# A change to a kernel

A Trainium2 kernel in raw Bass. Each change is traced through the code before it is run; then its result is given, and at the end why.

## The inputs

The reference program's inputs, by name, type and shape:

~~~text
L0_attn_x: float32 [8, 1024, 128]
L0_attn_ln_w: float32 [128]
L0_attn_ln_b: float32 [128]
L0_attn_in_proj_w: float32 [128, 800]
L0_attn_conv_w: float32 [512, 4]
L0_attn_conv_b: float32 [512]
L0_attn_dt_bias: float32 [32]
L0_attn_A_log: float32 [32]
L0_attn_D_skip: float32 [32]
L0_attn_rms_w: float32 [256]
L0_attn_out_proj_w: float32 [256, 128]
L0_attn_mlp_w1: float32 [128, 512]
L0_attn_mlp_b1: float32 [512]
L0_attn_mlp_w2: float32 [512, 128]
L0_attn_mlp_b2: float32 [128]
L0_ffn_Wr: float32 [128, 8]
L0_ffn_br: float32 [8]
L0_ffn_W1: float32 [8, 128, 512]
L0_ffn_b1: float32 [8, 512]
L0_ffn_W2: float32 [8, 512, 128]
L0_ffn_b2: float32 [8, 128]
~~~

## The kernel

This version passes the check below. Parts that the changes do not touch are left out, as marked.

~~~python
from contextlib import ExitStack
import concourse.bass as bass
from concourse import mybir
F32 = mybir.dt.float32
BF16 = mybir.dt.bfloat16
I32 = mybir.dt.int32
U32 = mybir.dt.uint32
ALU = mybir.AluOpType
ACT = mybir.ActivationFunctionType
AX = mybir.AxisListType
P = 128
SEQS, LEN, D = 8, 1024, 128
STEPS = LEN // P
TILES = SEQS * STEPS
TOKENS = SEQS * LEN
# ... lines 16 to 20 left out
CHUNK = 64
# ... lines 22 to 30 left out
COLS = SLOTS // P
FILLS = 2 * TOKENS // (8 * P)
ROWLEN = D + 2
STEEP = 2.0 ** 100
FAR = 65536.0
def need(eng, sem, t, back=0):
    value = t + 1 - back
    if not isinstance(value, int) or value > 0:
        eng.wait_ge(sem, value)
carrier = [None]
def need_apart(eng, sem, t, back=0):
    need(eng, sem, t, back)
# ... lines 43 to 60 left out
def build(nc, x, ln_w, ln_b, in_proj_w, conv_w, conv_b, dt_bias, A_log, D_skip, rms_w, out_proj_w,
          mlp_w1, mlp_b1, mlp_w2, mlp_b2, Wr, br, W1, b1, W2, b2, out):
    table = nc.dram_tensor("token_rows", (TOKENS, ROWLEN), F32, kind="Internal").ap()
    choice = nc.dram_tensor("choice_rows", (2 * TOKENS, D), F32, kind="Internal").ap()
    decays = nc.dram_tensor("decay_rows", (2, P, TILES * HEADS), F32, kind="Internal").ap()
    with ExitStack() as ctx:
        ctx.enter_context(nc.allow_non_contiguous_dma(reason="columns of a few hundred biases, one element a partition"))
        def sb(name, shape, dt=F32):
            return ctx.enter_context(nc.sbuf_tensor(name, shape, dt))
        stage_sems = []
        carrier[0] = nc.alloc_semaphore(name="carrier")
        def sem(name):
            s = nc.alloc_semaphore(name=name)
            stage_sems.append(s)
            return s
# ... lines 76 to 83 left out
        eps = sb("eps", [P, 1])
# ... lines 85 to 107 left out
        is_other, is_first = (sb(n, [P, COLS]) for n in ("is_other", "is_first"))
# ... lines 109 to 111 left out
        x1 = arena[:, 0:TILES * D].rearrange("p (t d) -> p t d", d=D)
        arena2 = sb("arena2", [P, TILES * ROWLEN])
# ... lines 114 to 116 left out
        arena3 = sb("arena3", [P, TILES * D])
# ... lines 118 to 125 left out
        with ExitStack() as st:
            st.callback(stage_over)
            def sbt(name, shape, dt=F32):
                return st.enter_context(nc.sbuf_tensor(name, shape, dt))
            def pst(name, shape):
                return st.enter_context(nc.psum_tensor(name, shape, F32))
            ONACT = 2
            QUARTERS = STEPS // 2
            QT = TILES // QUARTERS
# ... lines 135 to 137 left out
            xall = sbt("n_x", [P, TILES, D])
            hn = sbt("n_hn", [P, 2, SEQS, D])
            hc = sbt("n_hc", [P, SEQS - ONACT, D])
            stats = sbt("n_stats", [P, TILES, 6])
            sd2, scale2, sd1, shift2 = (sbt("n_" + n, [P, TILES]) for n in ("sd2", "scale2", "sd1", "shift2"))
# ... lines 143 to 154 left out
            s_x = [sem(f"n_x{g}") for g in range(STEPS)]
            (loaded, s_first, s_zrow, s_mask, s_ident, s_ones, s_masks, s_eps, s_stat, s_agg, s_root, s_sc, s_sh, s_hna, s_hc, s_hnp,
             s_turn, s_aff, s_halo, s_raw, s_raws, s_back, s_rawr, s_min, s_exp, s_ln, s_a, s_neg, s_dt, s_da, s_pc, s_post, s_pre,
             s_pg, s_gap, s_fin, s_all, s_fold) = (
                 sem("n_" + n) for n in (
                     "loaded", "first", "zrow", "mask", "ident", "ones", "masks", "eps", "stat", "agg", "root", "sc", "sh", "hna", "hc",
# ... lines 161 to 163 left out
            block = st.enter_context(nc.Block())
            def group(g):
                return slice(SEQS * g, SEQS * (g + 1))
# ... lines 167 to 171 left out
            def _(sp):
                for g in range(STEPS):
                    sp.dma_start(xall[:, group(g), :], x_v[g]).then_inc(s_x[g], 16)
# ... lines 175 to 187 left out
                assert len(loads) == LOADS
                for dst, src in loads:
                    sp.dma_start(dst, src).then_inc(loaded, 16)
                zeros = choice.rearrange("(n p r) d -> n p (r d)", p=P, r=8)
                sp.wait_ge(s_zrow, 1)
                for n in range(2 * TOKENS // (8 * P)):
                    sp.dma_start(zeros[n], zrow[:, :]).then_inc(filled, 16)
                sp.wait_ge(loaded, 16 * LOADS)
                need(sp, s_dt, QUARTERS - 1)
                sp.dma_start(decays[0], flat_all(dt)).then_inc(spilled, 16)
                need(sp, s_da, QUARTERS - 1)
                sp.dma_start(decays[1], flat_all(da)).then_inc(spilled, 16)
            @block.gpsimd
            def _(g_):
                g_.memset(ones[:, :], 1.0).then_inc(s_ones, 1)
                g_.memset(eps[:, :], EPS).then_inc(s_eps, 1)
# ... lines 204 to 209 left out
                g_.memset(xT[:, 0:SEQS, 0:HALO], 0.0).then_inc(s_halo, 1)
                n = 6
                g_.wait_ge(s_mask, n)
                def keep(ap, base, step, chan, cmp=ALU.is_ge, fill=0.0):
                    nonlocal n
                    g_.affine_select(out=ap, in_=ap, compare_op=cmp, fill=fill, base=base,
                                     pattern=[[step, ap.shape[-1]]], channel_multiplier=chan).then_inc(s_mask, 1)
# ... lines 217 to 220 left out
                for q in range(4):
                    part = centre[:, 32 * q:32 * q + 32]
                    if q % 2:
                        keep(part, 32 * q, 1, -1)
                        keep(part, -32 * q, 0, 1)
                    else:
                        keep(part, -32 * q - 1, -1, 1)
                        keep(part, 32 * q + 31, 0, -1)
                g_.sem_inc(s_masks, 1)
                def apply(g):
                    t = slice(SEQS * g + ONACT, SEQS * (g + 1))
                    wide = [P, SEQS - ONACT, D]
# ... lines 233 to 238 left out
                    g_.tensor_tensor(hn[:, g % 2, ONACT:SEQS, :], hc[:, :, :], scale2[:, t].unsqueeze(2).broadcast_to(wide),
# ... lines 240 to 243 left out
                for g in range(STEPS):
# ... lines 245 to 247 left out
                for c in range(P // CHUNK):
                    part = causal[:, CHUNK * c:CHUNK * (c + 1)]
                    keep(part, CHUNK * c, 1, -1)
                    keep(part, -CHUNK * c, 0, 1)
                halo(STEPS - 3)
                halo(STEPS - 2)
            @block.tensor
            def _(pe):
# ... lines 256 to 258 left out
                def turn(g):
# ... lines 260 to 262 left out
                    for b in range(SEQS):
# ... lines 264 to 279 left out
                def sums(q):
                    need(pe, s_da, q)
                    if q >= 2:
                        need(pe, s_aff, STEPS - 1)
                    pe.matmul(pC[q], centre[:, :], flat(da, q), start=True, stop=True).then_inc(s_pc, 1)
                def gaps(h):
                    c0, c1, c2 = 2 * QC * h, 2 * QC * h + QC, 2 * QC * h + 2 * QC
                    da_all = flat_all(da)
                    def rows_of(r, a0, a1, bank, at, first):
                        r = slice(32 * r, 32 * (r + 1))
# ... lines 290 to 309 left out
                for g in range(STEPS):
# ... lines 311 to 327 left out
            def _(a):
# ... lines 329 to 333 left out
                assert len(first) == FIRST
# ... lines 335 to 337 left out
                a.activation(warm[:, :], eps[:, :], ACT.Sqrt, bias=eps2[:, 0:1])
                def root(g):
                    need(a, s_agg, g)
                    a.activation(sd2[:, group(g)], mv[:, group(g), 1], ACT.Sqrt, bias=eps2[:, 0:1], scale=1.0 + EPS).then_inc(s_root, 1)
                def apply(g):
                    need(a, s_sh, g)
                    need(a, s_turn, g, 2)
                    for b in range(ONACT):
                        t = SEQS * g + b
                        i = a.activation(hn[:, g % 2, b, :], xall[:, t, :], ACT.Identity, bias=shift2[:, t:t + 1], scale=scale2[:, t:t + 1])
                    i.then_inc(s_hna, 1)
                def affine(g):
                    need(a, s_turn, g)
                    for h in range(2):
                        t = SEQS * g + 4 * h
                        i = a.activation(xT[:, t:t + 4, HALO:XBLK], pT[g % 2][:, h, :].rearrange("p (t c) -> p t c", c=P),
                                         ACT.Identity, bias=lnb[:, 0:1], scale=lnw[:, 0:1])
# ... lines 355 to 362 left out
                def ln(q):
                    need(a, s_exp, q)
                    a.activation(flat(work, q), flat(work, q), ACT.Ln, bias=1.0).then_inc(s_ln, 1)
                def powers(q):
                    need(a, s_pc, q)
                    a.activation(flat(pre, q), pC[q], ACT.Exp, scale=-1.0).then_inc(s_pre, 1)
                    a.activation(flat(post, q), pC[q], ACT.Exp).then_inc(s_post, 1)
                for g in range(STEPS):
# ... lines 371 to 379 left out
                apply(STEPS - 1)
                affine(STEPS - 2)
                kept(QUARTERS - 2)
                a.activation(sd1[:, :], mv[:, :, 1], ACT.Sqrt, bias=eps[:, 0:1]).then_inc(s_root, 1)
# ... lines 384 to 386 left out
                affine(STEPS - 1)
# ... lines 388 to 399 left out
            def _(v):
                def statistics(g):
                    v.wait_ge(s_x[g], 16)
                    for b in range(SEQS):
                        i = v.bn_stats(stats[:, SEQS * g + b, :], xall[:, SEQS * g + b, :])
                    i.then_inc(s_stat, 1)
                def moments(g):
                    need(v, s_stat, g)
                    for b in range(SEQS):
                        i = v.bn_aggr(mv[:, SEQS * g + b, :], stats[:, SEQS * g + b, :])
                    i.then_inc(s_agg, 1)
                def invert(g):
                    need(v, s_root, g)
                    v.reciprocal(scale2[:, group(g)], sd2[:, group(g)]).then_inc(s_sc, 1)
                def shift(g):
                    need(v, s_sc, g)
                    need(v, s_agg, g)
                    v.scalar_tensor_tensor(out=shift2[:, group(g)], in0=mv[:, group(g), 0], scalar=-1.0, in1=scale2[:, group(g)],
                                           op0=ALU.mult, op1=ALU.mult).then_inc(s_sh, 1)
# ... lines 419 to 436 left out
                for g in range(STEPS):
# ... lines 438 to 441 left out
                    if g >= 1:
                        shift(g - 1)
# ... lines 444 to 448 left out
                invert(STEPS - 1)
                shift(STEPS - 1)
# ... lines 451 to 453 left out
                need(v, s_root, STEPS)
                v.reciprocal(rstd[:, :], sd1[:, :]).then_inc(s_all, 1)
# ... lines 456 to 469 left out
        with ExitStack() as st:
            st.callback(stage_over)
            G2 = 2
            PAIRS = TILES // G2
            W = G2 * P
            WI = G2 * INNER
            BACK = SEQS // G2
            def sbt(name, shape, dt=F32):
                return st.enter_context(nc.sbuf_tensor(name, shape, dt))
            def pst(name, shape=[P, 512]):
                return st.enter_context(nc.psum_tensor(name, shape, F32))
# ... lines 481 to 488 left out
            state = sbt("s_state", [P, SEQS, INNER])
# ... lines 490 to 505 left out
            (s_z0, s_ptx, s_ptb, s_xt, s_bt, s_bs, s_cs, s_pg, s_gm, s_xa, s_dx, s_ps, s_sa, s_ua, s_sb, s_st, s_py, s_y1,
             s_y2, s_pz, s_zs, s_yg, s_sq, s_pyt, s_yt, s_po, s_o) = (sem("s_" + n) for n in (
                 "zero", "ptx", "ptb", "xt", "bt", "bs", "cs", "pg", "gm", "xa", "dx", "ps", "sa", "ua", "sb", "st", "py", "y1",
                 "y2", "pz", "zs", "yg", "sq", "pyt", "yt", "po", "o"))
            s_u, s_tap0, s_tap1, s_tap2, s_tap3 = ([sem(f"s_{n}{m}") for m in range(4)] for n in ("u", "ta", "tb", "tc", "td"))
            s_tap = [s_tap0, s_tap1, s_tap2, s_tap3]
            s_far, s_ext, s_inv, s_all, s_row = (sem("s_" + n) for n in ("far", "ext", "inv", "all", "row"))
            s_xf, s_mr, s_mm = (sem("s_" + n) for n in ("xfirst", "mr", "mm"))
            block = st.enter_context(nc.Block())
# ... lines 515 to 531 left out
            def _(sp):
                sp.dma_start(x_first[:, :, :], x.rearrange("b (s p) d -> s p b d", p=P)[0]).then_inc(s_xf, 16)
            @block.gpsimd
            def _(g):
                def carry_a(p):
                    need(g, s_py, p, 3)
                    need(g, s_ua, p, 3)
                    need(g, s_st, p, BACK)
                    g.tensor_tensor(heads(sa[:, p % 3, :]), heads(mine(p)), spread(gapA, p), ALU.mult).then_inc(s_sa, 1)
                def scale(p):
# ... lines 542 to 563 left out
                staged([(1, carry_a), (1, scale), (3, gated), (1, skip)])
            @block.tensor
            def _(pe):
# ... lines 567 to 589 left out
                def gram(p):
# ... lines 591 to 593 left out
                    for t in range(G2):
                        r = slice(P * t, P * (t + 1))
# ... lines 596 to 602 left out
                def states(p):
                    need(pe, s_bt, p)
                    need(pe, s_xa, p)
                    need(pe, s_st, p, 1)
                    for t in range(G2):
                        for c in range(2):
                            r = slice(CHUNK * c, CHUNK * (c + 1))
# ... lines 610 to 612 left out
                def outputs(p):
                    need(pe, s_gm, p)
                    need(pe, s_y1, p, 1)
                    for t in range(G2):
                        n = slice(INNER * t, INNER * (t + 1))
# ... lines 618 to 621 left out
                    for t in range(G2):
                        n = slice(INNER * t, INNER * (t + 1))
                        for c, carried in enumerate((sa[:, p % 3, n], sB[:, p % 2, n])):
                            r = slice(CHUNK * c, CHUNK * (c + 1))
# ... lines 626 to 647 left out
            def _(a):
                def first_tap(m):
                    def stage(p):
# ... lines 651 to 658 left out
                        a.activation(by_tile(cv[:, p % 2, m, :]), columns(m)[:, :, 0:P], ACT.Identity,
                                     bias=tap_b[:, m:m + 1], scale=tap_w[:, m, 0:1]).then_inc(s_tap[0][m], 1)
# ... lines 661 to 696 left out
                def residual_first(p):
# ... lines 698 to 703 left out
                    for i in range(2):
                        t = 2 * q + i
                        a.activation(res[:, q, i, :], x_first[:, t, :], ACT.Identity, bias=minus_m[:, t:t + 1], scale=rstd[:, t:t + 1])
# ... lines 707 to 709 left out
            def _(v):
# ... lines 711 to 732 left out
                def add_b(p):
                    need(v, s_sb, p)
                    v.tensor_tensor(mine(p), sB[:, p % 2, :], pS[1][:, 0:WI], ALU.add).then_inc(s_st, 1)
# ... lines 736 to 739 left out
                def extremes_of(p):
                    if 4 <= p < 12:
                        k = p - 4
                        part = post[:, TILES // 4 * (k // 2):TILES // 4 * (k // 2 + 1), :].rearrange("p t h -> p (t h)")
                        v.tensor_reduce(extremes[:, 4 * (k % 2) + k // 2:4 * (k % 2) + k // 2 + 1], part, AX.X,
# ... lines 745 to 749 left out
                    if p == 15:
                        v.wait_ge(s_ext, 2)
                        v.reciprocal(inverse[:, :], extreme[:, 1:2]).then_inc(s_inv, 1)
# ... lines 753 to 764 left out
        with nc.If(is_steep > 0):
            with ExitStack() as st:
                st.callback(stage_over)
                def sbt(name, shape, dt=F32):
                    return st.enter_context(nc.sbuf_tensor(name, shape, dt))
                def pst(name, shape=[P, 512]):
                    return st.enter_context(nc.psum_tensor(name, shape, F32))
# ... lines 772 to 780 left out
                state = sbt("g_state", [P, SEQS, INNER])
# ... lines 782 to 784 left out
                (s_masks, s_const, s_done, s_u, s_tap, s_xs, s_b, s_c, s_z, s_pz, s_ptr, s_xt, s_bt, s_da, s_sums, s_exp, s_pg,
                 s_g, s_xd, s_xr, s_dx, s_ud, s_pd, s_ed, s_w, s_py, s_pi, s_ps, s_dec, s_ya, s_yb, s_yc, s_yg, s_pyt, s_yt,
                 s_po) = (sem("g_" + n) for n in (
                     "masks", "const", "done", "u", "tap", "xs", "b", "c", "z", "pz", "ptr", "xt", "bt", "da", "sums", "exp", "pg",
                     "g", "xd", "xr", "dx", "ud", "pd", "ed", "w", "py", "pi", "ps", "dec", "ya", "yb", "yc", "yg", "pyt", "yt",
                     "po"))
                s_dts = sem("g_dts")
                block = st.enter_context(nc.Block())
# ... lines 793 to 801 left out
                def _(sp):
                    sp.wait_ge(spilled, 32)
                    sp.dma_start(dts.rearrange("p t h -> p (t h)"), decays[0]).then_inc(s_dts, 16)
                    sp.dma_start(das.rearrange("p t h -> p (t h)"), decays[1]).then_inc(s_dts, 16)
                @block.gpsimd
                def _(g):
# ... lines 808 to 810 left out
                    g.affine_select(out=upto[:, :], in_=upto[:, :], compare_op=ALU.is_ge, fill=0.0, base=0,
                                    pattern=[[1, P]], channel_multiplier=-1).then_inc(s_masks, 1)
                    g.affine_select(out=after[:, :], in_=after[:, :], compare_op=ALU.is_ge, fill=0.0, base=-1,
                                    pattern=[[-1, P]], channel_multiplier=1).then_inc(s_masks, 1)
                @block.tensor
                def _(pe):
                    pe.wait_ge(s_masks, 4)
                    with pe.Fori(0, TILES) as t:
# ... lines 819 to 848 left out
                        pe.matmul(pS[:, 0:INNER], cs[:, :], at_tile(state, t & (SEQS - 1)), start=True, stop=True).then_inc(s_pi, 1)
# ... lines 850 to 861 left out
                def _(a):
                    with a.Fori(0, TILES) as t:
                        need(a, s_u, t)
                        for m in range(4):
                            i = a.activation(cv[:, m, :], pU[m // 2][:, XBLK * (m % 2):XBLK * (m % 2) + P], ACT.Identity,
                                             bias=tap_b[:, m:m + 1], scale=tap_w[:, m, 0:1])
# ... lines 868 to 889 left out
                def _(v):
# ... lines 891 to 895 left out
                    with v.Fori(0, TILES) as t:
# ... lines 897 to 928 left out
                        mine = at_tile(state, t & (SEQS - 1))
# ... lines 930 to 933 left out
        with ExitStack() as st:
            st.callback(stage_over)
            NB, G = 4, 2
            GROUPS, N = TILES // G, G * P
            def sbt(name, shape, dt=F32):
                return st.enter_context(nc.sbuf_tensor(name, shape, dt))
            def pst(name, shape=[P, 512]):
                return st.enter_context(nc.psum_tensor(name, shape, F32))
            root_y, sd_y = (sbt("m_" + n, [P, TILES]) for n in ("rooty", "sdy"))
# ... lines 943 to 946 left out
            sd = sbt("m_sd", [P, 3, NB, G])
            rs = sbt("m_rs", [P, 3, NB, G])
# ... lines 949 to 958 left out
            s_x = [sem(f"m_x{k}") for k in range(2)]
            (s_r, s_res, s_h0, s_h0b, s_pT, s_hT, s_ph, s_h1a, s_h1b, s_pm, s_at, s_un, s_x1, s_xl, s_keep, s_px, s_xlT, s_pl,
             s_lg, s_hn) = (sem("m_" + n) for n in (
                 "r", "res", "h0", "h0b", "pT", "hT", "ph", "h1a", "h1b", "pm", "at", "un", "xone", "xl", "keep", "px",
                 "xlT", "pl", "lg", "hn"))
            s_ph2 = sem("m_ph2")
            s_extra2 = sem("m_extra2")
            s_st = [sem(f"m_st{i}") for i in range(3)]
            s_var = [sem(f"m_var{i}") for i in range(3)]
            s_sd = [sem(f"m_sd{i}") for i in range(3)]
            s_rs = [sem(f"m_rs{i}") for i in range(3)]
            x_v = x.rearrange("b (s p) d -> s p b d", p=P)
            block = st.enter_context(nc.Block())
            def skewed8(eng, stages):
                skewed(eng, GROUPS, 8, 16, stages)
            @block.sync
            def _(sp):
                for k in range(2):
                    sp.dma_start(rows[:, bass.ds(SEQS * k, SEQS), 0:D], x_v[k]).then_inc(s_x[k], 16)
                with sp.Fori(1, STEPS // 2) as j:
                    for k in range(2):
                        sp.wait_ge(s_x[k], 16 * j)
                        sp.dma_start(rows[:, bass.ds(2 * SEQS * j + SEQS * k, SEQS), 0:D],
# ... lines 982 to 985 left out
            def _(g_):
# ... lines 987 to 990 left out
                def add_x(g, m):
                    need_apart(g_, s_un, g)
                    g_.tensor_tensor(tiles(x1, g), rows[:, bass.ds(G * g, G), 0:D], un[:, m % NB], ALU.add).then_inc(s_x1, 1)
# ... lines 994 to 998 left out
            def _(a):
                def root(n):
                    def stage(g, m):
                        k = m % NB
                        need(a, s_var[n], g)
                        need(a, s_rs[n], g, NB)
                        a.activation(sd[:, n, k], mv[:, n, k, :, 1], ACT.Sqrt, bias=eps[:, 0:1]).then_inc(s_sd[n], 1)
                    return stage
                def centre_x(g, m):
# ... lines 1008 to 1011 left out
                    for i in range(G):
                        t = bass.ds(G * g + i, 1)
                        ins = a.activation(res[:, m % NB, i, :], rows[:, t, 0:D].rearrange("p a d -> p (a d)"), ACT.Identity, bias=minus_m[:, t], scale=rstd[:, t])
                    ins.then_inc(s_res, 1)
                def turned(g, m):
                    need(a, s_pT, g)
                    need(a, s_ph, g, NB)
                    a.activation(hT[:, m % NB, :], pT[:, 0:N], ACT.Identity, bias=lnb[:, 0:1], scale=lnw[:, 0:1]).then_inc(s_hT, 1)
                def relus(g, m):
                    need(a, s_pm, g, NB)
                    for half_, (ready, done) in enumerate(((s_ph, s_h1a), (s_ph2, s_h1b))):
                        need(a, ready, g)
                        for c in range(2 * half_, 2 * half_ + 2):
                            ins = a.activation(h1[:, m % NB, c, :], pH[half_][:, N * (c % 2):N * (c % 2 + 1)], ACT.Relu,
                                               bias=b1_col[:, c:c + 1])
# ... lines 1027 to 1031 left out
                a.activation(sd_y[:, :], ssq[:, :], ACT.Sqrt, bias=eps[:, 0:1], scale=1.0 / INNER).then_inc(s_extra2, 1)
                skewed8(a, [(0, centre_x), (1, root(0)), (7, root(1)), (10, root(2)), (3, turned), (12, turned_xl), (4, relus)])
            @block.vector
            def _(v):
                def x1_of(g):
                    return lambda i: x1[:, bass.ds(G * g + i, 1), :].rearrange("p a d -> p (a d)")
                def statistics(n, of):
                    def stage(g, m):
                        need(v, s_rs[n], g, NB)
                        need(v, (s_h0, s_at, s_x1)[n], g)
                        for i in range(G):
                            ins = v.bn_stats(stats[:, n, m % NB, i, :], of(g, m % NB)(i))
                        ins.then_inc(s_st[n], 1)
                    return stage
                def moments(n):
                    def stage(g, m):
                        need_apart(v, s_st[n], g)
                        for i in range(G):
                            ins = v.bn_aggr(mv[:, n, m % NB, i, :], stats[:, n, m % NB, i, :])
                        ins.then_inc(s_var[n], 1)
                    return stage
                def normed(n, dst, src, k, done):
                    for i in range(G):
                        ins = v.tensor_scalar(dst[:, k, i, :], src(i), mv[:, n, k, i, 0:1], rs[:, n, k, i:i + 1],
# ... lines 1056 to 1073 left out
                def apply0(g, m):
                    need(v, s_rs[0], g)
# ... lines 1076 to 1082 left out
                def apply1(g, m):
                    need(v, s_rs[1], g)
                    need(v, s_x1, g, NB)
                    normed(1, un, of_at(g, m % NB), m % NB, s_un)
                def apply2(g, m):
                    need(v, s_rs[2], g)
# ... lines 1089 to 1095 left out
                def invert(n):
                    def stage(g, m):
                        need(v, s_sd[n], g)
                        v.reciprocal(rs[:, n, m % NB], sd[:, n, m % NB]).then_inc(s_rs[n], 1)
                    return stage
                v.wait_ge(s_extra2, 1)
                v.reciprocal(root_y[:, :], sd_y[:, :]).then_inc(s_r, 1)
# ... lines 1103 to 1146 left out
        with ExitStack() as st:
            st.callback(stage_over)
            def sbt(name, shape, dt=F32):
                return st.enter_context(nc.sbuf_tensor(name, shape, dt))
            def pst(name, shape=[P, 512]):
                return st.enter_context(nc.psum_tensor(name, shape, F32))
            E = EXPERTS
            pr, eq, w, gt_, f1, f2, gates, selq = (sbt("r_" + n, [P, TILES, E]) for n in (
                "pr", "eq", "w", "gt", "f1", "f2", "gates", "selq"))
            rev = sbt("r_rev", [P, E])
            mx, sm, m1, m2, wm = (sbt("r_" + n, [P, TILES]) for n in ("mx", "sm", "m1", "m2", "wm"))
            slot, part_i = (sbt("r_" + n, [P, TILES], I32) for n in ("slot", "part"))
            col_of, lane_of, high = (sbt("r_" + n, [P, 2 * TILES, 2], BF16) for n in ("col", "lane", "high"))
# ... lines 1160 to 1162 left out
            SETS = 2 * TILES // SET
# ... lines 1164 to 1166 left out
            acc, vals, vacant = sbt("r_acc", [P, 2, COLS]), sbt("r_vals", [P, COLS]), sbt("r_vacant", [P, COLS])
            pL = pst("r_pL")
            s_hot, s_mm, s_rows = sem("r_hot"), sem("r_mm"), sem("r_rows")
            s_here, s_high, s_low, s_bits = (sem("r_" + n) for n in ("here", "high", "low", "bits"))
# ... lines 1171 to 1181 left out
            base = sbt("r_base", [P, 1])
# ... lines 1183 to 1185 left out
            s_c, s_v, s_ex, s_exp, s_q, s_pg, s_tot, s_end, s_off, s_pos, s_pi, s_go = (
                sem("r_" + n) for n in ("c", "v", "ex", "exp", "q", "pg", "tot", "end", "off", "pos", "pi", "go"))
            s_digit, s_cand, s_later, s_found, s_cnt_v, s_cnt_a, s_hi, s_low_i, s_lo, s_fine = (
                sem("r_" + n) for n in ("digit", "cand", "later", "found", "cnt_v", "cnt_a", "hi", "low_i", "lo", "fine"))
            LOW = 7
            COARSE, FINE = 10, 4
            ROUNDS = COARSE + FINE
            unit = [1.0] * COARSE + [2.0 ** -LOW] * FINE
            step = [5.0 ** (COARSE - 1 - i) for i in range(COARSE)] + [5.0 ** (FINE - 1 - i) * 2.0 ** -LOW for i in range(FINE)]
            start_of = [(step[i], 2 * step[i], unit[i] / 2 - 3 * step[i], unit[i] / 2 - 4 * step[i]) for i in range(ROUNDS)]
            starts = sbt("r_starts", [P, ROUNDS, 4])
            moves = sbt("r_moves", [P, ROUNDS, 4])
            block = st.enter_context(nc.Block())
# ... lines 1199 to 1212 left out
            def over_e(ap):
                return ap.unsqueeze(2).broadcast_to([P, TILES, E])
            def by_chunk(ap, q):
                return ap.rearrange("p (h q b) e -> p q e b h", h=2, q=4)[:, q]
            @block.gpsimd
            def _(g):
                g.memset(full[:, :], 1.0).then_inc(s_c, 1)
# ... lines 1220 to 1226 stand in the diff
                g.iota(own[:, :], [[0, 1]], base=0, channel_multiplier=1, allow_small_or_imprecise_dtypes=True).then_inc(s_c, 1)
                g.memset(base[:, :], -1.0).then_inc(s_c, 1)
                g.wait_ge(s_c, 5)
                n = 5
                se = same_e[:, :].rearrange("p (e c) -> p e c", c=16)
                for b_, s_, m_ in ((0, -16, 1), (15, 16, -1)):
                    g.affine_select(out=se, in_=se, compare_op=ALU.is_ge, fill=0.0, base=b_, pattern=[[s_, E], [0, 16]],
                                    channel_multiplier=m_).then_inc(s_c, 1)
                    n += 1
                    g.wait_ge(s_c, n)
                g.affine_select(out=before[:, :], in_=same_e[:, :], compare_op=ALU.is_ge, fill=0.0, base=-1,
                                pattern=[[1, P]], channel_multiplier=-1).then_inc(s_c, 1)
                for e in range(1, E):
                    g.affine_select(out=base[:, :], in_=base[:, :], compare_op=ALU.is_ge, fill=REGION * e - 1.0,
                                    base=16 * e - 1, pattern=[[0, 1]], channel_multiplier=-1).then_inc(s_c, 1)
                    g.wait_ge(s_c, n + 1 + e)
                g.memset(enough[:, 0:2], float(CAP))
                g.memset(enough[:, 2:4], float(2 * CAP - TOKENS))
                for i in range(ROUNDS):
                    for o in range(4):
                        g.memset(starts[:, i, o:o + 1], start_of[i][o])
                    g.memset(moves[:, i, 0:2], step[i])
                    ins = g.memset(moves[:, i, 2:4], -step[i])
# ... lines 1250 to 1256 stand in the diff
                sp.wait_ge(s_rows, 16 * STEPS)
            @block.scalar
            def _(a):
                a.wait_ge(s_ex, 1)
                a.activation(pr[:, :, :], gt_[:, :, :], ACT.Exp).then_inc(s_exp, 1)
                a.wait_ge(s_low_i, 1)
                a.activation(lo[:, :], lo_i[:, :], ACT.Copy, scale=2.0 ** -LOW).then_inc(s_lo, 1)
                def counted_above(i):
# ... lines 1265 to 1267 left out
                    for o in range(2):
                        ins = a.activation(signs[:, o, :], src[:, :], ACT.Sign, bias=cand[:, 2 + o:3 + o], accum_out=cnt[:, 2 + o:3 + o])
# ... lines 1270 to 1272 left out
                def low_digit(j, k):
# ... lines 1274 to 1276 left out
                    a.activation(digits[:, k, :, 1, :], here[:, k], ACT.Identity, scale=own[:, 0:1]).then_inc(s_low, 1)
# ... lines 1278 to 1307 left out
            def _(v):
                chain = [0]
                def link(ins):
                    chain[0] += 1
                    ins.then_inc(s_v, 1)
                    v.wait_ge(s_v, chain[0])
                def first_of(first, weight):
                    link(v.tensor_tensor(w[:, :, :], eq[:, :, :], rev[:, :].unsqueeze(1).broadcast_to([P, TILES, E]), ALU.mult))
                    link(v.tensor_reduce(weight, w[:, :, :], AX.X, ALU.max))
                    link(v.tensor_tensor(first, w[:, :, :], over_e(weight), ALU.is_equal))
                link(v.tensor_reduce(mx[:, :], logits[:, :, :], AX.X, ALU.max))
                v.tensor_tensor(gt_[:, :, :], logits[:, :, :], over_e(mx[:, :]), ALU.subtract).then_inc(s_ex, 1)
                link(v.tensor_tensor(eq[:, :, :], logits[:, :, :], over_e(mx[:, :]), ALU.is_equal))
# ... lines 1321 to 1324 left out
                link(v.reciprocal(m1[:, :], sm[:, :]))
# ... lines 1326 to 1328 left out
                link(v.tensor_tensor(eq[:, :, :], gt_[:, :, :], over_e(m2[:, :]), ALU.is_equal))
# ... lines 1330 to 1347 left out
                def counts(i):
                    need(v, s_cand, i)
                    src = hi if i < COARSE else fine
                    for o in range(2):
                        ins = v.tensor_scalar((above, same)[o][:, :], src[:, :], cand[:, o:o + 1], 0.0, ALU.is_ge, ALU.add,
# ... lines 1353 to 1360 left out
                def decide(i):
                    need(v, s_tot, i)
                    v.scalar_tensor_tensor(out=reach[:, :], in0=pC[:, 0:4], scalar=1.0, in1=enough[:, :], op0=ALU.mult, op1=ALU.is_ge,
# ... lines 1364 to 1395 left out
                link(v.tensor_scalar(same[:, :], fine[:, :], t, None, ALU.is_equal))
# ... lines 1397 to 1404 left out
                v.tensor_scalar(offs[:, 5:6], offs[:, 4:5], -1.0, float(CAP), ALU.mult, ALU.add).then_inc(s_v, 1)
                chain[0] += 1
                link(v.tensor_tensor(offs[:, 6:7], offs[:, 0:1], offs[:, 1:2], ALU.add))
                link(v.tensor_scalar(offs[:, 6:7], offs[:, 6:7], base[:, 0:1], -FAR, ALU.add, ALU.add))
# ... lines 1409 to 1418 left out
                for c, f in enumerate((f1, f2)):
                    link(v.tensor_tensor(w[:, :, :], f[:, :, :], gates[:, :, :], ALU.mult))
                    link(v.tensor_reduce(mx[:, :], w[:, :, :], AX.X, ALU.add))
                    link(v.tensor_scalar(slot[:, :], mx[:, :], FAR, None, ALU.add))
                    link(v.tensor_scalar(part_i[:, :], slot[:, :], P - 1, None, ALU.bitwise_and))
                    link(v.tensor_copy(lane_of[:, TILES * c:TILES * (c + 1), :], part_i[:, :].unsqueeze(2).broadcast_to([P, TILES, 2])))
                    link(v.tensor_scalar(part_i[:, :], slot[:, :], 7, None, ALU.logical_shift_right))
                    link(v.tensor_copy(col_of[:, TILES * c:TILES * (c + 1), :], part_i[:, :].unsqueeze(2).broadcast_to([P, TILES, 2])))
                def mark(j, k):
                    i = 4 * j + k
                    need(v, s_low, i, 4)
                    v.tensor_tensor(paired(here[:, k]), counted(cols, COLS), twice(col_of, i, COLS), ALU.is_equal).then_inc(s_here, 1)
                    need(v, s_mm, i, 4)
                    v.tensor_tensor(paired(hot[:, k]), counted(lanes, P), twice(lane_of, i, P), ALU.is_equal).then_inc(s_hot, 1)
                    need(v, s_here, i)
                    v.tensor_tensor(paired(digits[:, k, :, 0, :]), paired(here[:, k]), twice(high, i, COLS), ALU.mult).then_inc(s_high, 1)
# ... lines 1435 to 1449 stand in the diff
        with ExitStack() as st:
            st.callback(stage_over)
            sizes = []
            for e in range(EXPERTS):
                sizes += (2, 4, 4) if e == 0 else (4, 4, 2) if e == EXPERTS - 1 else (4, 3, 3)
            TOTAL = len(sizes)
            STEP = TOTAL // EXPERTS
            starts = [sum(sizes[:n]) for n in range(TOTAL + 1)]
            assert starts[TOTAL] == COLS
# ... lines 1459 to 1462 left out
            def sbt(name, shape, dt=F32):
                return st.enter_context(nc.sbuf_tensor(name, shape, dt))
            def pst(name, shape=[P, 512]):
                return st.enter_context(nc.psum_tensor(name, shape, F32))
            xg = arena2[:, 0:RING * WIDE * ROWLEN].rearrange("p (k i c) -> p k i c", k=RING, c=ROWLEN)
            yo = arena3[:, 0:RING * WIDE * D].rearrange("p (k i d) -> p k i d", k=RING, d=D)
            g1, g2, gate = (sbt("e_" + n, [P, RING, WIDE]) for n in ("g1", "g2", "gate"))
            xgT = sbt("e_xgT", [P, 3, WIDE * P])
            hb = sbt("e_h", [P, 2, NF, WIDE * P])
            oT = sbt("e_oT", [P, 2, WIDE * P])
            we1 = sbt("e_w1", [P, 2, FF])
            we2 = sbt("e_w2", [P, 2, NF, D])
# ... lines 1475 to 1496 stand in the diff
                        if 0 <= i - lag < steps:
                            stage(i - lag)
            pT = [pst("e_pT0"), pst("e_pT1")]
            pH = [pst(f"e_pH{c}") for c in range(NF)]
            pO, pB = pst("e_pO"), pst("e_pB")
            s_we = [sem("e_we0"), sem("e_we1")]
            s_xg = [sem(f"e_xg{k}") for k in range(RING)]
            s_scat = [sem(f"e_scat{k}") for k in range(RING)]
            (s_rows, s_turned, s_bias, s_g1, s_g2, s_gate, s_pt, s_xgT, s_ph, s_h, s_po, s_o, s_pb, s_yo) = (
                sem("e_" + n) for n in ("rows", "turned", "bias", "g1", "g2", "gate", "pt", "xgT", "ph", "h", "po", "o", "pb", "yo"))
            block = st.enter_context(nc.Block())
            def staged(stages):
                in_turn(TOTAL, stages)
            def expert(n):
                return n // STEP
            def columns(n):
                return slice(starts[n], starts[n + 1])
            def blocks_upto(n):
                return sum(sizes[m] for m in range(n % RING, n + 1, RING))
# ... lines 1516 to 1520 left out
            def _(sp):
                sp.dma_start(brows[0:EXPERTS * NF, :], b1.rearrange("e (c p) -> (e c) p", p=P)).then_inc(s_rows, 16)
                sp.dma_start(brows[EXPERTS * NF:NR, :], b2).then_inc(s_rows, 16)
                for e in range(EXPERTS):
                    if e >= 2:
                        need(sp, s_po, STEP * (e - 1) - 1)
                    sp.dma_start(we1[:, e % 2, :], W1[e]).then_inc(s_we[e % 2], 16)
                    sp.dma_start(we2[:, e % 2], W2[e].rearrange("(c p) d -> p c d", p=P)).then_inc(s_we[e % 2], 16)
# ... lines 1529 to 1539 stand in the diff
            def _(g):
                def fetch(n):
                    need(g, s_pt, n, RING)
                    need(g, s_g1, n, RING)
                    need(g, s_g2, n, RING)
                    for i in range(sizes[n]):
                        c = starts[n] + i
                        g.indirect_dma_start(xg[:, n % RING, i, :], None, table,
                                             bass.IndirectOffsetOnAxis(ap=token_of[:, c:c + 1], axis=0),
                                             bounds_check=TOKENS - 1, oob_is_err=False).then_inc(s_xg[n % RING], 16)
                def leave(n):
                    need(g, s_yo, n)
                    for i in range(sizes[n]):
                        c = starts[n] + i
                        g.indirect_dma_start(choice, bass.IndirectOffsetOnAxis(ap=choice_of[:, c:c + 1], axis=0),
                                             yo[:, n % RING, i, :], None, bounds_check=2 * TOKENS - 1,
                                             oob_is_err=False).then_inc(s_scat[n % RING], 16)
                g.wait_ge(filled, 16 * FILLS)
# ... lines 1558 to 1565 stand in the diff
                    arrived(pe, n)
                    need(pe, s_xgT, n, 2)
                    for i in range(sizes[n]):
                        ins = pe.transpose(pT[n % 2][:, P * i:P * (i + 1)], xg[:, n % RING, i, 0:D], ident[:, :])
                    ins.then_inc(s_pt, 1)
                def up(n):
                    weights(pe, n)
# ... lines 1573 to 1597 left out
            def _(a):
                def silus(n):
                    need(a, s_po, n, 2)
                    w = P * sizes[n]
                    for c in range(NF):
                        f = NF * expert(n) + c
                        need(a, s_ph, NF * n + c)
                        a.activation(hb[:, n % 2, c, 0:w], pH[c][:, 0:w], ACT.Silu, bias=bcols[:, f:f + 1]).then_inc(s_h, 1)
                def outs(n):
                    need(a, s_po, n)
                    need(a, s_pb, n, 2)
                    w = P * sizes[n]
                    f = EXPERTS * NF + expert(n)
                    a.activation(oT[:, n % 2, 0:w], pO[:, 0:w], ACT.Identity, bias=bcols[:, f:f + 1]).then_inc(s_o, 1)
                a.wait_ge(s_turned, 1)
                a.activation(bcols[:, :], pB[:, 0:NR], ACT.Copy).then_inc(s_bias, 1)
                a.wait_ge(s_bias, 1)
# ... lines 1615 to 1625 stand in the diff
            def _(v):
                def gates_of(n):
                    k, w = n % RING, sizes[n]
                    arrived(v, n)
                    need(v, s_yo, n, RING)
                    v.tensor_tensor(g1[:, k, 0:w], xg[:, k, 0:w, D], is_first[:, columns(n)], ALU.mult).then_inc(s_g1, 1)
                    v.tensor_tensor(g2[:, k, 0:w], xg[:, k, 0:w, D + 1], is_other[:, columns(n)], ALU.mult).then_inc(s_g2, 1)
# ... lines 1633 to 1641 left out
                    need(v, s_pb, n)
                    if n >= RING:
                        v.wait_ge(s_scat[k], 16 * blocks_upto(n - RING))
                    need(v, s_gate, n)
                    v.tensor_tensor(yo[:, k, 0:w, :], pB[:, 0:P * w].rearrange("p (i d) -> p i d", d=D),
                                    gate[:, k, 0:w].unsqueeze(2).broadcast_to([P, w, D]), ALU.mult).then_inc(s_yo, 1)
                staged([(4, results), (0, fetched), (0, gates_of)])
# ... lines 1649 to 1671 stand in the diff
        'L0_attn_mlp_b1', 'L0_attn_mlp_w2', 'L0_attn_mlp_b2', 'L0_ffn_Wr', 'L0_ffn_br', 'L0_ffn_W1', 'L0_ffn_b1',
        'L0_ffn_W2', 'L0_ffn_b2']
def kernel(**inputs):
    import numpy as _np
    import concourse.bacc as _bacc
    from concourse import mybir as _mybir
    from concourse.bass_utils import run_bass_kernel_spmd as _run
# ... lines 1679 to 1684 left out
    args.append(nc.dram_tensor("out_0_dram", (SEQS, LEN, D), F32, kind="ExternalOutput").ap())
# ... lines 1686 to 1688 left out
~~~

## The check

Each version is built for the chip and then run in the instruction-level simulator with its race detector on. The run must end, and the outputs must be finite and agree with the reference within bounds. A version can fail by a data race, a semaphore race, a deadlock, NaN or inf, wrong values, a read of memory that it has not written, or a refusal by the build. The simulator fills memory that was never written with NaN and refuses most reads of bytes that still belong to an earlier tile.

## Change 1, to the kernel above

~~~diff
--- before.py
+++ after.py
@@ -1220,7 +1220,7 @@
                 g.memset(same_e[:, :], 1.0).then_inc(s_c, 1)
                 g.iota(rev[:, :], [[-1, E]], base=E, channel_multiplier=0, allow_small_or_imprecise_dtypes=True).then_inc(s_c, 1)
                 for c in range(2):
-                    g.iota(high[:, TILES * c:TILES * (c + 1), :], [[1, STEPS], [STEPS, SEQS], [0, 2]], base=1 + TILES * c, channel_multiplier=0,
+                    g.iota(high[:, TILES * c:TILES * (c + 1), :], [[1, TILES], [0, 2]], base=1 + TILES * c, channel_multiplier=0,
                            allow_small_or_imprecise_dtypes=True)
                 g.iota(cols[:, :], [[1, COLS]], base=0, channel_multiplier=0, allow_small_or_imprecise_dtypes=True)
                 g.iota(lanes[:, :], [[1, P]], base=0, channel_multiplier=0, allow_small_or_imprecise_dtypes=True)
@@ -1250,7 +1250,7 @@
                 ins.then_inc(s_bits, 1)
             @block.sync
             def _(sp):
-                rows_d = table.rearrange("(b s p) c -> s p b c", s=STEPS, p=P)
+                rows_d = table.rearrange("(p s b) c -> s p b c", s=STEPS, p=P)
                 sp.wait_ge(s_go, 2)
                 for step in range(STEPS):
                     sp.dma_start(rows_d[step], rows[:, SEQS * step:SEQS * (step + 1), :]).then_inc(s_rows, 16)
@@ -1435,15 +1435,17 @@
                 sets(v, mark)
                 v.wait_ge(s_mm, SETS)
                 link(v.tensor_copy(acc[:, :, :].rearrange("p d c -> p (d c)"), pL[:, 0:2 * COLS]))
-                link(v.scalar_tensor_tensor(out=vals[:, :], in0=acc[:, 0, :], scalar=float(P), in1=acc[:, 1, :],
+                link(v.scalar_tensor_tensor(out=vals[:, :], in0=acc[:, 1, :], scalar=float(TILES), in1=acc[:, 0, :],
                                             op0=ALU.mult, op1=ALU.add))
-                link(v.tensor_scalar(vals[:, :], vals[:, :], -float(P), None, ALU.add))
-                link(v.tensor_scalar(vacant[:, :], acc[:, 0, :], 0.0, FAR + P, ALU.is_equal, ALU.mult))
-                link(v.tensor_scalar(is_other[:, :], vals[:, :], float(TOKENS), None, ALU.is_ge))
+                link(v.tensor_scalar(vals[:, :], vals[:, :], -1.0, None, ALU.add))
+                link(v.tensor_scalar(vacant[:, :], acc[:, 0, :], 0.0, FAR, ALU.is_equal, ALU.mult))
+                link(v.tensor_scalar(is_other[:, :], acc[:, 0, :], float(TILES + 1), None, ALU.is_ge))
                 link(v.tensor_scalar(is_first[:, :], is_other[:, :], -1.0, 1.0, ALU.mult, ALU.add))
-                link(v.tensor_tensor(acc[:, 1, :], vals[:, :], vacant[:, :], ALU.add))
+                link(v.tensor_tensor(vacant[:, :], vals[:, :], vacant[:, :], ALU.add))
+                link(v.scalar_tensor_tensor(out=acc[:, 1, :], in0=is_other[:, :], scalar=float(TOKENS - TILES), in1=vacant[:, :],
+                                            op0=ALU.mult, op1=ALU.add))
                 link(v.tensor_copy(choice_of[:, :], acc[:, 1, :]))
-                link(v.scalar_tensor_tensor(out=vals[:, :], in0=is_other[:, :], scalar=-float(TOKENS), in1=vals[:, :],
+                link(v.scalar_tensor_tensor(out=vals[:, :], in0=is_other[:, :], scalar=-float(TILES), in1=vals[:, :],
                                             op0=ALU.mult, op1=ALU.add))
                 link(v.tensor_scalar(vals[:, :], vals[:, :], 0.0, None, ALU.max))
                 link(v.tensor_copy(token_of[:, :], vals[:, :]))
@@ -1475,22 +1477,29 @@
             brows = sbt("e_brows", [NR, P])
             bcols = sbt("e_bcols", [P, NR])
             CG = 4
-            GROUPS = TILES // CG
-            ys = arena3[:, :].rearrange("p (g v d) -> p g v d", v=CG, d=D)
-            yb = arena2[:, 0:TILES * D].rearrange("p (g v d) -> p g v d", v=CG, d=D)
+            widths = [CG] * 14 + [2, 2, 2, 1, 1]
+            GROUPS = len(widths)
+            first_tile = [sum(widths[:g]) for g in range(GROUPS + 1)]
+            assert first_tile[GROUPS] == TILES
+            ys = arena3[:, :].rearrange("p (t d) -> p t d", d=D)
+            yb = arena2[:, 0:TILES * D].rearrange("p (t d) -> p t d", d=D)
             c_st = sbt("c_stats", [P, 2, CG, 6])
             c_mv = sbt("c_mv", [P, GROUPS, CG, 2])
             c_rs = sbt("c_rs", [P, GROUPS, CG])
             c_sd = sbt("c_sd", [P, GROUPS, CG])
             c_sh = sbt("c_shift", [P, GROUPS, CG])
+            c_nm = sbt("c_minus", [P, GROUPS, CG])
             s_in = [sem(f"c_in{g}") for g in range(GROUPS)]
-            (s_ys2, s_st, s_var, s_sd, s_rs, s_sh, s_yna, s_ot, s_out) = (
-                sem("c_" + n) for n in ("ys", "st", "var", "sd", "rs", "shift", "yna", "ot", "out"))
-            first_v = choice[0:TOKENS].rearrange("(u v s p) d -> s u p v d", v=CG, s=STEPS, p=P)
-            other_v = choice[TOKENS:2 * TOKENS].rearrange("(u v s p) d -> s u p v d", v=CG, s=STEPS, p=P)
-            out_v = out.rearrange("(u v) (s p) d -> s u p v d", v=CG, p=P)
+            (s_ys2, s_st, s_var, s_nm, s_sd, s_rs, s_sh, s_yna, s_ot, s_out) = (
+                sem("c_" + n) for n in ("ys", "st", "var", "minus", "sd", "rs", "shift", "yna", "ot", "out"))
+            first_v = choice[0:TOKENS].rearrange("(p s b) d -> s p b d", s=STEPS, p=P)
+            other_v = choice[TOKENS:2 * TOKENS].rearrange("(p s b) d -> s p b d", s=STEPS, p=P)
+            out_v = out.rearrange("b (s p) d -> s p b d", p=P)
+            def of_group(g):
+                return slice(first_tile[g], first_tile[g + 1])
             def part(v_, g):
-                return v_[g // 2, g % 2]
+                step, b = divmod(first_tile[g], SEQS)
+                return v_[step][:, b:b + widths[g], :]
             def in_turn(steps, stages):
                 for i in range(steps + max(lag for lag, _ in stages)):
                     for lag, stage in stages:
@@ -1529,11 +1538,11 @@
                 for n in range(TOTAL - RING, TOTAL):
                     sp.wait_ge(s_scat[n % RING], 16 * blocks_upto(n))
                 def load(g):
-                    sp.dma_start(ys[:, g], part(first_v, g)).then_inc(s_in[g], 16)
-                    sp.dma_start(yb[:, g], part(other_v, g)).then_inc(s_in[g], 16)
+                    sp.dma_start(ys[:, of_group(g)], part(first_v, g)).then_inc(s_in[g], 16)
+                    sp.dma_start(yb[:, of_group(g)], part(other_v, g)).then_inc(s_in[g], 16)
                 def store(g):
                     need(sp, s_ot, g)
-                    sp.dma_start(part(out_v, g), ys[:, g]).then_inc(s_out, 16)
+                    sp.dma_start(part(out_v, g), ys[:, of_group(g)]).then_inc(s_out, 16)
                 in_turn(GROUPS, [(0, load), (8, store)])
                 sp.wait_ge(s_out, 16 * GROUPS)
             @block.gpsimd
@@ -1558,8 +1567,15 @@
                 staged([(0, fetch), (LAG, leave)])
                 def both(n):
                     g.wait_ge(s_in[n], 32)
-                    g.tensor_tensor(ys[:, n], ys[:, n], yb[:, n], ALU.add).then_inc(s_ys2, 1)
-                in_turn(GROUPS, [(0, both)])
+                    g.tensor_tensor(ys[:, of_group(n)], ys[:, of_group(n)], yb[:, of_group(n)], ALU.add).then_inc(s_ys2, 1)
+                def minus_mean(n):
+                    need(g, s_var, n)
+                    g.tensor_scalar(c_nm[:, n, 0:widths[n]], c_mv[:, n, 0:widths[n], 0], -1.0, None, ALU.mult).then_inc(s_nm, 1)
+                def shift(n):
+                    need(g, s_nm, n)
+                    need(g, s_rs, n)
+                    g.tensor_tensor(c_sh[:, n, 0:widths[n]], c_nm[:, n, 0:widths[n]], c_rs[:, n, 0:widths[n]], ALU.mult).then_inc(s_sh, 1)
+                in_turn(GROUPS, [(0, both), (1, minus_mean), (1, shift)])
             @block.tensor
             def _(pe):
                 def turn(n):
@@ -1615,11 +1631,13 @@
                 staged([(2, silus), (3, outs)])
                 def rooted(g):
                     need(a, s_var, g)
-                    a.activation(c_sd[:, g, :], c_mv[:, g, :, 1], ACT.Sqrt, bias=eps[:, 0:1]).then_inc(s_sd, 1)
+                    w = widths[g]
+                    a.activation(c_sd[:, g, 0:w], c_mv[:, g, 0:w, 1], ACT.Sqrt, bias=eps[:, 0:1]).then_inc(s_sd, 1)
                 def normal(g):
                     need(a, s_sh, g)
-                    for i in range(CG):
-                        ins = a.activation(ys[:, g, i, :], ys[:, g, i, :], ACT.Identity, bias=c_sh[:, g, i:i + 1], scale=c_rs[:, g, i:i + 1])
+                    for i in range(widths[g]):
+                        t = first_tile[g] + i
+                        ins = a.activation(ys[:, t, :], ys[:, t, :], ACT.Identity, bias=c_sh[:, g, i:i + 1], scale=c_rs[:, g, i:i + 1])
                     ins.then_inc(s_yna, 1)
                 in_turn(GROUPS, [(0, rooted), (1, normal)])
             @block.vector
@@ -1649,23 +1667,20 @@
                 def moments(g):
                     need(v, s_var, g, 2)
                     need(v, s_ys2, g)
-                    for i in range(CG):
-                        ins = v.bn_stats(c_st[:, g % 2, i, :], ys[:, g, i, :])
+                    for i in range(widths[g]):
+                        ins = v.bn_stats(c_st[:, g % 2, i, :], ys[:, first_tile[g] + i, :])
                     ins.then_inc(s_st, 1)
                 def combined(g):
                     need(v, s_st, g)
-                    for i in range(CG):
+                    for i in range(widths[g]):
                         ins = v.bn_aggr(c_mv[:, g, i, :], c_st[:, g % 2, i, :])
                     ins.then_inc(s_var, 1)
                 def inverse(g):
                     need(v, s_sd, g)
-                    v.reciprocal(c_rs[:, g, :], c_sd[:, g, :]).then_inc(s_rs, 1)
-                    need(v, s_rs, g)
-                    v.scalar_tensor_tensor(out=c_sh[:, g, :], in0=c_mv[:, g, :, 0], scalar=-1.0, in1=c_rs[:, g, :],
-                                           op0=ALU.mult, op1=ALU.mult).then_inc(s_sh, 1)
+                    v.reciprocal(c_rs[:, g, 0:widths[g]], c_sd[:, g, 0:widths[g]]).then_inc(s_rs, 1)
                 def add_x1(g):
                     need(v, s_yna, g)
-                    v.tensor_tensor(ys[:, g], ys[:, g], x1[:, CG * g:CG * (g + 1), :], ALU.add).then_inc(s_ot, 1)
+                    v.tensor_tensor(ys[:, of_group(g)], ys[:, of_group(g)], x1[:, of_group(g), :], ALU.add).then_inc(s_ot, 1)
                 in_turn(GROUPS, [(0, moments), (1, inverse), (0, combined), (2, add_x1)])
 _INS = ['L0_attn_x', 'L0_attn_ln_w', 'L0_attn_ln_b', 'L0_attn_in_proj_w', 'L0_attn_conv_w', 'L0_attn_conv_b',
         'L0_attn_dt_bias', 'L0_attn_A_log', 'L0_attn_D_skip', 'L0_attn_rms_w', 'L0_attn_out_proj_w', 'L0_attn_mlp_w1',
~~~

### Trace

1. The diff, in order.
   - Hunk 1: the iota into `high` becomes `[[1, TILES], [0, 2]]`.
   - Hunk 2: `rows_d`, the DRAM view of `table`, becomes `(p s b)`.
   - Hunk 3: the decode of `acc` into `vals`, `vacant`, `is_other`, `choice_of` and `token_of`.
   - Hunk 4: `widths` with 19 groups, flat `ys`/`yb`, wider `c_*` buffers, new `c_nm` and `s_nm`, 19 `s_in`, new `first_v`/`other_v`/`out_v` views and `part`.
   - Hunk 5: SP `load` and `store` by `of_group`.
   - Hunk 6: gpsimd `both`, new `minus_mean` and `shift`.
   - Hunk 7: scalar `rooted` and `normal` by width.
   - Hunk 8: vector `moments`, `combined`, `inverse` (without the shift) and `add_x1`.

2. The values in `high`. With base `1 + TILES * c`, tile t gets 1 + t for c = 0 (1 to 64) and 65 + t for c = 1 (65 to 128). The output is `[P, 64, 2]` and the pattern counts are 64 and 2. Is 128 exact in BF16? Integers up to 256 are, so it is. The instruction count and its place before later increments are unchanged.

3. Row numbering. `(p s b)` with s = 8 and b = 8 puts rows tile t = 8s + b of partition p at 64p + t. The source `rows[:, SEQS * step:SEQS * (step + 1), :]` is `[128, 8, 130]`, as is `rows_d[step]`. Step 0 covers t = 0..7, step 3 covers 24..31, step 7 covers 56..63. All 8192 rows are written once, and SP still waits for `16 * STEPS`.

4. The decode. `digits[..., 0, :]` is `here * high` and `digits[..., 1, :]` is `here * own`, where `own` is the partition number. So acc0 = 1 + t + 64c and acc1 = p.
   - `vals` = 64p + acc0 - 1 = 64p + t + 64c. For p = 127, t = 63, c = 1 this is 8255.
   - `is_other` = acc0 >= 65, true exactly for c = 1.
   - `choice_of` = vals + vacant + is_other * (8192 - 64). The example gives 16383 = 8192 + 8191, the last row. For c = 0, p = 0, t = 0 it gives 0.
   - `token_of` = vals - 64 * is_other = 8191 in the example.

   Does an empty slot leak into `choice`? There acc0 = acc1 = 0, so vals = -1, vacant = 65536 and choice = 65535, beyond `bounds_check=2 * TOKENS - 1`, with `oob_is_err=False`. Its token index is -1, raised to 0 by the max, so the fetch stays in bounds. `vals` is not overwritten before the last subtraction, and acc1 is overwritten only after its read. Every instruction is under `link`, which waits on its own increment, so no read is stale.

5. The combine views. `choice[0:TOKENS]` as `(p s b) d -> s p b d` reads row 64p + 8s + b, matching step 4; `other_v` starts at 8192 and matches c = 1. `out_v` sends tile 8s + b to sequence b, position 128s + p, which agrees with the load `x.rearrange("b (s p) d -> s p b d", p=P)` used for `rows`. `x1` is indexed by the same tile number.

6. Widths. Fourteen fours make 56; 2, 2, 2, 1, 1 make 64, so the assert holds with 19 groups. Does a group straddle a step? Starts are 0, 4, ..., 52, 56, 58, 60, 62, 63. Group 0 gives step 0, b 0..3; group 13 gives step 6, b 4..7; group 18 gives step 7, b 7..7. None crosses a multiple of 8. Each DMA side is `[128, w, 128]`.

7. Space and semaphores. `c_mv` grows 512 to 608 bytes, three others 256 to 304 each, and `c_nm` adds 304: 544 bytes a partition, small. This stage's semaphores grow by four. What `stage_over` does with `stage_sems` is left out, so the total cannot be formed.

8. Partial columns. `c_sd`, `c_rs`, `c_nm` and `c_sh` are written in `0:widths[g]` and read in the same range. `normal` and `combined` run `range(widths[g])`. In group 18 only column 0 is touched. Is an unwritten column read? None is.

9. The new gpsimd instructions. `minus_mean` reads SBUF `c_mv` with stride 2 and writes SBUF `c_nm`; no PSUM, so the operands are legal there. It waits for `s_var` at n + 1, raised by the last `bn_aggr` of the group; the Trainium skill's PSUM page states that the VectorE queue is strict FIFO, and `rooted` relies on the same count. `shift` waits for `s_nm` at n + 1, covering its own engine's write, and `s_rs` at n + 1, covering `reciprocal`. The GPSIMD page of the Trainium skill warns that consecutive Pool instructions are no barrier between cores; the `s_nm` wait supplies the order anyway.

10. The removed vector lines. `need(v, s_rs, g)` went with the old shift, its only consumer. `normal` reads `c_rs` but waits only for `s_sh`. Is that unordered? gpsimd waits for `s_rs` before issuing `shift`, which raises `s_sh`, so `reciprocal` precedes `normal` through the chain. In-place `normal` on `ys` follows `bn_stats` through `s_st`, `s_var`, `s_nm`, `s_sh`.

11. Deadlock. gpsimd trip i: `both(i)`, `minus_mean(i-1)`, `shift(i-1)`. Vector trip i: `moments(i)`, `inverse(i-1)`, `combined(i)`, `add_x1(i-2)`. Scalar trip i: `rooted(i)`, `normal(i-1)`.
    - Trip 0: `both(0)` raises `s_ys2` to 1; `moments(0)`, `combined(0)` give `s_var` = 1; `rooted(0)` gives `s_sd` = 1.
    - Trip 1: `both(1)`, then `minus_mean(0)` passes; `shift(0)` needs `inverse(0)`, which stands after `moments(1)`, already fed by `both(1)`, and `s_sd` = 1 is there. `normal(0)` follows `rooted(1)`, which needs `combined(1)`, which follows `inverse(0)`.
    - Trip 9: `shift(8)` needs `inverse(8)`, fed by `both(9)` and `rooted(8)`; before `rooted(8)` stands `normal(6)`, needing `shift(6)` of gpsimd trip 7, already done. Vector's `add_x1(7)` needs `normal(7)`, after `rooted(8)` and `shift(7)` of gpsimd trip 8.
    - Trip 19: `shift(18)` needs `inverse(18)`; no `moments` remains. `normal(18)` and, in trip 20, `add_x1(18)` follow.

    No cycle appears.

12. Reuse and DMA. `c_st` slot g % 2 waits for `s_var` at g - 1, so group g - 2 is combined. `load` runs after every `s_scat` wait, so `yo` and `xg` are finished under `ys` and `yb`. Each `s_in[g]` gets two 16s and one wait for 32. `store(g)` waits for `s_ot` at g + 1; the end wait is 16 * 19 = 304, equal to the 19 stores.

13. Weighing. The numbering is changed consistently at all its users, and the new pipeline is fully waited. The riskiest access is gpsimd `shift` reading `c_rs` and `c_nm`; `need(g, s_nm, n)` and `need(g, s_rs, n)` close it. The remaining uncertainty lies in unprinted lines such as `stage_over`. The forecast is a pass.

Verdict before the run: it passes the check (chance of passing: 88 in 100).

### Result

The version passed the check. It also gave the right result on a Trainium2 chip.

## Why change 1 passed

A near version deadlocked:

~~~text
DeadlockException: Deadlock detected!
simulate(): machine quiescent with 29 timeline(s) still parked — deadlock:
  core 0 I-10588: parked on SemWait { wait: SyncWait { sync_type: semaphore, id: 130, ant_name: Some("c_ot"), wait_mode: sem_ge_imm, wait_value: Some(1), wait_reg: None }, receive_overhead_ns: 0 }
  core 0 I-11207: parked on SemWait { wait: SyncWait { sync_type: semaphore, id: 127, ant_name: Some("c_rs"), wait_mode: sem_ge_imm, wait_value: Some(1), wait_reg: None }, receive_overhead_ns: 35 }
[cut]
~~~

From that version to this one:

~~~diff
--- before.py
+++ after.py
@@ -1576,5 +1576,5 @@
                     need(g, s_rs, n)
                     g.tensor_tensor(c_sh[:, n, 0:widths[n]], c_nm[:, n, 0:widths[n]], c_rs[:, n, 0:widths[n]], ALU.mult).then_inc(s_sh, 1)
-                in_turn(GROUPS, [(1, shift), (0, both), (0, minus_mean)])
+                in_turn(GROUPS, [(0, both), (1, minus_mean), (1, shift)])
             @block.tensor
             def _(pe):
~~~

The easiest place to break was the new order of gpsimd work: `shift` needs a result that depends on gpsimd's own later `both`. `in_turn(GROUPS, [(0, both), (1, minus_mean), (1, shift)])` keeps it right.

In vector trip 1, `inverse(0)` stands after `moments(1)`, which needs `s_ys2` at 2, raised by `both(1)`. In the passing list, gpsimd trip 1 issues `both(1)`, `minus_mean(0)`, `shift(0)`. So `both(1)` is ahead of the wait on `s_rs`.

The near version's `[(1, shift), (0, both), (0, minus_mean)]` runs `shift(0)` first in trip 1. It waits for `s_rs` at 1, `both(1)` sits behind it, `moments(1)` stays at `s_ys2`, and `inverse(0)` never runs. This matches the message: one timeline is parked on `c_rs` with value 1, the wait `need(g, s_rs, n)` for n = 0. The one on `c_ot` with value 1 is the `need(sp, s_ot, g)` of `store(0)`, starved downstream. The vector's park on `c_ys` is likely among the cut lines.

The rule comes from the code: a wait blocks everything later on its queue, so the increments it depends on must not stand behind it.

The trace in hindsight. The forecast was right. Step 11 decided it: it placed `inverse(0)` after `moments(1)`, "already fed by `both(1)`", which is the edge that the near version closes into a cycle.

The result settles the open doubt of step 7, where `stage_over` and the semaphore total rested on left-out lines.

To carry over. When a stage moves to an engine that also feeds the stage's producer, as `shift` moved to the engine running `both`, run the first trips of both queues and check that the feeding stage of the next group is issued before the wait.
